# Gather pipelining in the embedding-row stage: completion semaphores per slot and field, and the waits of GpSimd and TensorE on them

A Trainium2 kernel in raw Bass, reviewed for correctness before it was run.

## The reference

~~~python
import numpy as np
import jax
import jax.numpy as jnp
def _softmax(x, axis=-1):
    return jax.nn.softmax(x, axis=axis)
def _gelu(x):
    return jax.nn.gelu(x, approximate=True)
def _silu(x):
    return jax.nn.silu(x)
def _sigmoid(x):
    return jax.nn.sigmoid(x)
def _layernorm(x, axis=-1, eps=1e-05):
    m = jnp.mean(x, axis=axis, keepdims=True)
    v = jnp.var(x, axis=axis, keepdims=True)
    return (x - m) / jnp.sqrt(v + eps)
def _scatter_add(tgt, idx, src, axis=0):
    return tgt.at[idx].add(src)
def _segment_sum(src, seg, n):
    return jax.ops.segment_sum(src, seg, n)
kernel_name = 'mk_dlrm_tower_d1_rec_r8_b513ad'
def setup_inputs(seed: int=0):
    np.random.seed(seed)
    _w = jnp.asarray
    def _rec_inputs():
        import jax
        import jax.numpy as jnp
        _tk = jax.random.key(seed)
        dense_ctx = jax.random.normal(jax.random.fold_in(_tk, 190), (2048, 16), jnp.float32)
        ids = jnp.stack([jax.random.randint(jax.random.fold_in(_tk, 200 + f), (2048,), 0, v, jnp.int32) for f, v in enumerate([125000, 125000, 125000, 1000, 1000, 1250, 1250, 12500, 1250, 12500, 1250, 1250, 1250, 1250, 1000, 1000, 12500, 12500, 12500, 1000, 1250, 1250, 12500, 1250, 1250, 1000, 12500, 1250, 1250, 1000, 1000, 1000, 1000, 1000, 1250, 1250, 1000, 1000, 1250, 1000])], axis=1)
        tbl_0 = 0.05 * jax.random.normal(jax.random.fold_in(_tk, 500 + 0), (125000, 64), jnp.float32)
        tbl_1 = 0.05 * jax.random.normal(jax.random.fold_in(_tk, 500 + 1), (125000, 64), jnp.float32)
        tbl_2 = 0.05 * jax.random.normal(jax.random.fold_in(_tk, 500 + 2), (125000, 64), jnp.float32)
        tbl_3 = 0.05 * jax.random.normal(jax.random.fold_in(_tk, 500 + 3), (1000, 64), jnp.float32)
        tbl_4 = 0.05 * jax.random.normal(jax.random.fold_in(_tk, 500 + 4), (1000, 64), jnp.float32)
        tbl_5 = 0.05 * jax.random.normal(jax.random.fold_in(_tk, 500 + 5), (1250, 64), jnp.float32)
        tbl_6 = 0.05 * jax.random.normal(jax.random.fold_in(_tk, 500 + 6), (1250, 64), jnp.float32)
        tbl_7 = 0.05 * jax.random.normal(jax.random.fold_in(_tk, 500 + 7), (12500, 64), jnp.float32)
        tbl_8 = 0.05 * jax.random.normal(jax.random.fold_in(_tk, 500 + 8), (1250, 64), jnp.float32)
        tbl_9 = 0.05 * jax.random.normal(jax.random.fold_in(_tk, 500 + 9), (12500, 64), jnp.float32)
        tbl_10 = 0.05 * jax.random.normal(jax.random.fold_in(_tk, 500 + 10), (1250, 64), jnp.float32)
        tbl_11 = 0.05 * jax.random.normal(jax.random.fold_in(_tk, 500 + 11), (1250, 64), jnp.float32)
        tbl_12 = 0.05 * jax.random.normal(jax.random.fold_in(_tk, 500 + 12), (1250, 64), jnp.float32)
        tbl_13 = 0.05 * jax.random.normal(jax.random.fold_in(_tk, 500 + 13), (1250, 64), jnp.float32)
        tbl_14 = 0.05 * jax.random.normal(jax.random.fold_in(_tk, 500 + 14), (1000, 64), jnp.float32)
        tbl_15 = 0.05 * jax.random.normal(jax.random.fold_in(_tk, 500 + 15), (1000, 64), jnp.float32)
        tbl_16 = 0.05 * jax.random.normal(jax.random.fold_in(_tk, 500 + 16), (12500, 64), jnp.float32)
        tbl_17 = 0.05 * jax.random.normal(jax.random.fold_in(_tk, 500 + 17), (12500, 64), jnp.float32)
        tbl_18 = 0.05 * jax.random.normal(jax.random.fold_in(_tk, 500 + 18), (12500, 64), jnp.float32)
        tbl_19 = 0.05 * jax.random.normal(jax.random.fold_in(_tk, 500 + 19), (1000, 64), jnp.float32)
        tbl_20 = 0.05 * jax.random.normal(jax.random.fold_in(_tk, 500 + 20), (1250, 64), jnp.float32)
        tbl_21 = 0.05 * jax.random.normal(jax.random.fold_in(_tk, 500 + 21), (1250, 64), jnp.float32)
        tbl_22 = 0.05 * jax.random.normal(jax.random.fold_in(_tk, 500 + 22), (12500, 64), jnp.float32)
        tbl_23 = 0.05 * jax.random.normal(jax.random.fold_in(_tk, 500 + 23), (1250, 64), jnp.float32)
        tbl_24 = 0.05 * jax.random.normal(jax.random.fold_in(_tk, 500 + 24), (1250, 64), jnp.float32)
        tbl_25 = 0.05 * jax.random.normal(jax.random.fold_in(_tk, 500 + 25), (1000, 64), jnp.float32)
        tbl_26 = 0.05 * jax.random.normal(jax.random.fold_in(_tk, 500 + 26), (12500, 64), jnp.float32)
        tbl_27 = 0.05 * jax.random.normal(jax.random.fold_in(_tk, 500 + 27), (1250, 64), jnp.float32)
        tbl_28 = 0.05 * jax.random.normal(jax.random.fold_in(_tk, 500 + 28), (1250, 64), jnp.float32)
        tbl_29 = 0.05 * jax.random.normal(jax.random.fold_in(_tk, 500 + 29), (1000, 64), jnp.float32)
        tbl_30 = 0.05 * jax.random.normal(jax.random.fold_in(_tk, 500 + 30), (1000, 64), jnp.float32)
        tbl_31 = 0.05 * jax.random.normal(jax.random.fold_in(_tk, 500 + 31), (1000, 64), jnp.float32)
        tbl_32 = 0.05 * jax.random.normal(jax.random.fold_in(_tk, 500 + 32), (1000, 64), jnp.float32)
        tbl_33 = 0.05 * jax.random.normal(jax.random.fold_in(_tk, 500 + 33), (1000, 64), jnp.float32)
        tbl_34 = 0.05 * jax.random.normal(jax.random.fold_in(_tk, 500 + 34), (1250, 64), jnp.float32)
        tbl_35 = 0.05 * jax.random.normal(jax.random.fold_in(_tk, 500 + 35), (1250, 64), jnp.float32)
        tbl_36 = 0.05 * jax.random.normal(jax.random.fold_in(_tk, 500 + 36), (1000, 64), jnp.float32)
        tbl_37 = 0.05 * jax.random.normal(jax.random.fold_in(_tk, 500 + 37), (1000, 64), jnp.float32)
        tbl_38 = 0.05 * jax.random.normal(jax.random.fold_in(_tk, 500 + 38), (1250, 64), jnp.float32)
        tbl_39 = 0.05 * jax.random.normal(jax.random.fold_in(_tk, 500 + 39), (1000, 64), jnp.float32)
        _rk = jax.random.fold_in(_tk, 7)
        W_top1 = 0.0354441 * jax.random.normal(jax.random.fold_in(_tk, 801), (796, 512), jnp.float32)
        W_top2 = 0.0441942 * jax.random.normal(jax.random.fold_in(_tk, 802), (512, 256), jnp.float32)
        W_top3 = 0.0625 * jax.random.normal(jax.random.fold_in(_tk, 803), (256, 1), jnp.float32)
        b_top1 = jnp.zeros((512,), jnp.float32)
        b_top2 = jnp.zeros((256,), jnp.float32)
        return (dense_ctx, ids, tbl_0, tbl_1, tbl_2, tbl_3, tbl_4, tbl_5, tbl_6, tbl_7, tbl_8, tbl_9, tbl_10, tbl_11, tbl_12, tbl_13, tbl_14, tbl_15, tbl_16, tbl_17, tbl_18, tbl_19, tbl_20, tbl_21, tbl_22, tbl_23, tbl_24, tbl_25, tbl_26, tbl_27, tbl_28, tbl_29, tbl_30, tbl_31, tbl_32, tbl_33, tbl_34, tbl_35, tbl_36, tbl_37, tbl_38, tbl_39, W_top1, b_top1, W_top2, b_top2, W_top3)
    dense_ctx, ids, tbl_0, tbl_1, tbl_2, tbl_3, tbl_4, tbl_5, tbl_6, tbl_7, tbl_8, tbl_9, tbl_10, tbl_11, tbl_12, tbl_13, tbl_14, tbl_15, tbl_16, tbl_17, tbl_18, tbl_19, tbl_20, tbl_21, tbl_22, tbl_23, tbl_24, tbl_25, tbl_26, tbl_27, tbl_28, tbl_29, tbl_30, tbl_31, tbl_32, tbl_33, tbl_34, tbl_35, tbl_36, tbl_37, tbl_38, tbl_39, W_top1, b_top1, W_top2, b_top2, W_top3 = _rec_inputs()
    def _L0_rec_setup():
        import jax, jax.numpy as jnp
        import numpy as np
        B, N, E = (1024, 40, 64)
        P = N * (N - 1) // 2
        def _pair_indices(n):
            row, col = ([], [])
            for i in range(n - 1):
                for j in range(i + 1, n):
                    row.append(i)
                    col.append(j)
            return (np.asarray(row), np.asarray(col))
        key = jax.random.key(seed)
        k1, k2 = jax.random.split(key)
        inputs = jax.random.normal(k1, (B, N, E), dtype=jnp.float32)
        std = float(np.sqrt(2.0 / (E + E)))
        param = jax.random.normal(k2, (E, P, E), dtype=jnp.float32) * std
        return {'inputs': inputs, 'param': param}
    _L0_rec_all = _L0_rec_setup()
    _L0_rec_in = {k: v for k, v in _L0_rec_all.items() if k in ('param',)}
    del _L0_rec_all
    return {'dense_ctx': dense_ctx, 'ids': ids, 'tbl_0': tbl_0, 'tbl_1': tbl_1, 'tbl_2': tbl_2, 'tbl_3': tbl_3, 'tbl_4': tbl_4, 'tbl_5': tbl_5, 'tbl_6': tbl_6, 'tbl_7': tbl_7, 'tbl_8': tbl_8, 'tbl_9': tbl_9, 'tbl_10': tbl_10, 'tbl_11': tbl_11, 'tbl_12': tbl_12, 'tbl_13': tbl_13, 'tbl_14': tbl_14, 'tbl_15': tbl_15, 'tbl_16': tbl_16, 'tbl_17': tbl_17, 'tbl_18': tbl_18, 'tbl_19': tbl_19, 'tbl_20': tbl_20, 'tbl_21': tbl_21, 'tbl_22': tbl_22, 'tbl_23': tbl_23, 'tbl_24': tbl_24, 'tbl_25': tbl_25, 'tbl_26': tbl_26, 'tbl_27': tbl_27, 'tbl_28': tbl_28, 'tbl_29': tbl_29, 'tbl_30': tbl_30, 'tbl_31': tbl_31, 'tbl_32': tbl_32, 'tbl_33': tbl_33, 'tbl_34': tbl_34, 'tbl_35': tbl_35, 'tbl_36': tbl_36, 'tbl_37': tbl_37, 'tbl_38': tbl_38, 'tbl_39': tbl_39, 'W_top1': W_top1, 'b_top1': b_top1, 'W_top2': W_top2, 'b_top2': b_top2, 'W_top3': W_top3, 'L0_rec_param': _L0_rec_in['param']}
def reference(dense_ctx, ids, tbl_0, tbl_1, tbl_2, tbl_3, tbl_4, tbl_5, tbl_6, tbl_7, tbl_8, tbl_9, tbl_10, tbl_11, tbl_12, tbl_13, tbl_14, tbl_15, tbl_16, tbl_17, tbl_18, tbl_19, tbl_20, tbl_21, tbl_22, tbl_23, tbl_24, tbl_25, tbl_26, tbl_27, tbl_28, tbl_29, tbl_30, tbl_31, tbl_32, tbl_33, tbl_34, tbl_35, tbl_36, tbl_37, tbl_38, tbl_39, W_top1, b_top1, W_top2, b_top2, W_top3, L0_rec_param):
    import jax
    import jax.numpy as jnp
    def _L0_rec_ref(inputs, param):
        import jax, jax.numpy as jnp
        import numpy as np
        B, N, E = (1024, 40, 64)
        P = N * (N - 1) // 2
        def _pair_indices(n):
            row, col = ([], [])
            for i in range(n - 1):
                for j in range(i + 1, n):
                    row.append(i)
                    col.append(j)
            return (np.asarray(row), np.asarray(col))
        n = inputs.shape[1]
        rowidx, colidx = _pair_indices(n)
        p = inputs[:, rowidx]
        q = inputs[:, colidx]
        out = jnp.einsum('bie,fie,bif->bi', p, param, q)
        return out[:, None, :]
    e = jnp.stack([tbl_0[ids[:, 0]], tbl_1[ids[:, 1]], tbl_2[ids[:, 2]], tbl_3[ids[:, 3]], tbl_4[ids[:, 4]], tbl_5[ids[:, 5]], tbl_6[ids[:, 6]], tbl_7[ids[:, 7]], tbl_8[ids[:, 8]], tbl_9[ids[:, 9]], tbl_10[ids[:, 10]], tbl_11[ids[:, 11]], tbl_12[ids[:, 12]], tbl_13[ids[:, 13]], tbl_14[ids[:, 14]], tbl_15[ids[:, 15]], tbl_16[ids[:, 16]], tbl_17[ids[:, 17]], tbl_18[ids[:, 18]], tbl_19[ids[:, 19]], tbl_20[ids[:, 20]], tbl_21[ids[:, 21]], tbl_22[ids[:, 22]], tbl_23[ids[:, 23]], tbl_24[ids[:, 24]], tbl_25[ids[:, 25]], tbl_26[ids[:, 26]], tbl_27[ids[:, 27]], tbl_28[ids[:, 28]], tbl_29[ids[:, 29]], tbl_30[ids[:, 30]], tbl_31[ids[:, 31]], tbl_32[ids[:, 32]], tbl_33[ids[:, 33]], tbl_34[ids[:, 34]], tbl_35[ids[:, 35]], tbl_36[ids[:, 36]], tbl_37[ids[:, 37]], tbl_38[ids[:, 38]], tbl_39[ids[:, 39]]], axis=1)
    z = _L0_rec_ref(e, L0_rec_param)
    z = z.reshape(z.shape[0], -1)
    h = jnp.concatenate([z, dense_ctx], axis=1)
    h = jnp.maximum(h @ W_top1 + b_top1, 0.0)
    h = jnp.maximum(h @ W_top2 + b_top2, 0.0)
    y = h @ W_top3
    return y
_drawn_inputs = setup_inputs
def setup_inputs(seed=0):
    import zlib
    import numpy as np
    out = dict(_drawn_inputs(seed))
    spreads = {'b_top1': (0.0, 0.1), 'b_top2': (0.0, 0.1)}
    factors = {}
    for name, (base, spread) in spreads.items():
        noise = np.random.default_rng([zlib.crc32(name.encode()), seed]).standard_normal(out[name].shape)
        drawn = base * np.exp(spread * noise) if base else spread * noise
        out[name] = jnp.asarray(drawn.astype(out[name].dtype))
    for name, factor in factors.items():
        out[name] = (out[name] * factor).astype(out[name].dtype)
    return out
~~~

## The kernel before

This version passed the check below.

~~~python
from contextlib import ExitStack
import concourse.bass as bass
from concourse import mybir
F32 = mybir.dt.float32
I32 = mybir.dt.int32
ALU = mybir.AluOpType
ACT = mybir.ActivationFunctionType
P = 128
E = 64
FIELDS = 40
BATCH = 2048
DENSE = 16
H1, H2 = 512, 256
TILES = FIELDS // 2
NB = 512
CHUNKS = BATCH // NB
BT = NB // P
UNITS = [(m, k) for m in range(TILES) for k in range(m + 1)]
NU = len(UNITS)
BLOCKS = [(u, jj, k == m) for u, (m, k) in enumerate(UNITS) for jj in ((0, 1) if k < m else (1,))]
NBLK = len(BLOCKS)
BLOCKS_OF = [[b for b, (v, _, _) in enumerate(BLOCKS) if v == u] for u in range(NU)]
ALL_UNITS = CHUNKS * NU
ALL_TILES = CHUNKS * TILES
LAST_ROW = NU - TILES
IDX = FIELDS * BT
PIECE = 15
NPIECE = NU // PIECE
PW = PIECE * P
W_SLOTS = 3
G_SLOTS = 8
RING = 7
PROD_SLOTS = 12
LAG = 3
SUMS = 16
COLS = 4
GROUPS = NBLK // SUMS
Z_FIRST = [0, 4, 8, 12, 16, 20, 23, 25]
ZT = len(Z_FIRST) - 1
Z_SLOTS = ZT + 2
DENSE_TILE = 5
DENSE_AT = (24, 56)
DENSE_PART = 8
HEAD_TILES = 4
TOWER_ROW = 7
KH1, KH2 = H1 // P, H2 // P
STEPS = KH1 + KH2 + 1
def pair(i, j):
    return i * FIELDS - i * (i + 1) // 2 + j - i - 1
def first_unit(m):
    return m * (m + 1) // 2
def z_tile_of(g):
    return max(t for t in range(ZT) if Z_FIRST[t] <= g)
def z_row(b):
    t = z_tile_of(b // SUMS)
    v = b - Z_FIRST[t] * SUMS
    return t, 32 * (v % COLS) + 2 * (v // COLS)
def prep_at(tile):
    c, m = divmod(tile, TILES)
    if c == 0 and m < HEAD_TILES + 1:
        return first_unit(m)
    if c == 0 and m < 10:
        return first_unit(m) - 2
    if m < HEAD_TILES:
        return (c - 1) * NU + LAST_ROW + 6 + 3 * m
    return c * NU + first_unit(m - 1) + 1
def group_at(group):
    c, g = divmod(group, GROUPS)
    return c * NU + BLOCKS[SUMS * g + SUMS - 1][0] + LAG
def groups_before(unit):
    c, u = divmod(unit, NU)
    return c * GROUPS + BLOCKS_OF[u][-1] // SUMS + 1
def step_at(c, s):
    return (c + 1) * NU + first_unit(TOWER_ROW + s) + 4
TILES_AT = {}
for _t in range(ALL_TILES):
    TILES_AT.setdefault(prep_at(_t), []).append(_t)
STEPS_AT = {step_at(_c, _s): (_c, _s) for _c in range(CHUNKS - 1) for _s in range(STEPS)}
def bank_plan():
    takers = []
    for unit in range(ALL_UNITS):
        takers += [("tile", t) for t in TILES_AT.get(unit, ())]
        if unit in STEPS_AT:
            c, s = STEPS_AT[unit]
            takers.append(("step", c * STEPS + s))
        takers += [("unit", unit)] * len(BLOCKS_OF[unit % NU])
    takers += [("step", (CHUNKS - 1) * STEPS + s) for s in range(STEPS)]
    banks, before, owner = {}, {}, [None] * RING
    for i, taker in enumerate(takers):
        banks.setdefault(taker, []).append(i % RING)
        before.setdefault(taker, []).append(owner[i % RING])
        owner[i % RING] = taker
    return banks, before
BANKS, BEFORE = bank_plan()
def bilinear_tower(nc, tables, idx, dense_t, weights, w1z, b1c, w2p, b2c, w3c, out):
    with ExitStack() as ctx:
        def sb(name, shape, dt=F32):
            return ctx.enter_context(nc.sbuf_tensor(name, shape, dt))
        def ps(name, shape):
            return ctx.enter_context(nc.psum_tensor(name, shape, F32))
        def sem(name):
            return ctx.enter_context(nc.semaphore(name))
        idx_all = sb("idx_all", [P, CHUNKS * IDX], I32)
        rows = sb("rows", [P, G_SLOTS, BT, 2 * E])
        e_t = sb("e_t", [P, TILES, NB])
        w = sb("w", [P, W_SLOTS, PW])
        prod = sb("prod", [P, PROD_SLOTS, 2, NB])
        z_t = sb("z_t", [P, Z_SLOTS, NB])
        w1 = sb("w1", [P, ZT * H1])
        w2 = sb("w2", [P, KH1, H2])
        w3 = sb("w3", [P, KH2])
        b1 = sb("b1", [P, KH1])
        b2 = sb("b2", [P, KH2])
        h1 = sb("h1", [P, KH1, NB])
        h2 = sb("h2", [P, KH2, NB])
        ident = sb("ident", [P, P])
        strip = sb("strip", [P, 62])
        y = h1[0:1, 0, :]
        ring = ps("ring", [P, RING, NB])
        z_ps = ps("z_ps", [P, NB])
        consts = sem("consts")
        strip_written = sem("strip_written")
        idx_in = sem("idx_in")
        mlp_in = sem("mlp_in")
        gathered = [sem(f"gathered{i}") for i in range(G_SLOTS)]
        w_in = [sem(f"w_in{i}") for i in range(W_SLOTS)]
        dense_in = sem("dense_in")
        transposed = sem("transposed")
        e_ready = sem("e_ready")
        t_ready = sem("t_ready")
        t_free = sem("t_free")
        summed = sem("summed")
        z_copied = sem("z_copied")
        step_ps = sem("step_ps")
        step_done = sem("step_done")
        y_out = sem("y_out")
        block = ctx.enter_context(nc.Block())
        @block.sync
        def _(sp):
            def load(piece):
                slot, n = piece % W_SLOTS, piece % NPIECE
                sp.dma_start(w[:, slot, :], weights[:, n * PW:(n + 1) * PW]).then_inc(w_in[slot], 16)
            sp.dma_start(idx_all[:, :IDX], idx[:, :IDX]).then_inc(idx_in, 16)
            load(0)
            sp.wait_ge(transposed, 1)
            sp.dma_start(idx_all[:, IDX:], idx[:, IDX:]).then_inc(idx_in, 16)
            for piece in range(1, W_SLOTS):
                load(piece)
            for dst, src in ((b1[:, :], b1c), (b2[:, :], b2c), (w3[:, :], w3c), (w2[:, :, :], w2p), (w1[:, :], w1z)):
                sp.dma_start(dst, src).then_inc(mlp_in, 16)
            for piece in range(W_SLOTS, CHUNKS * NPIECE):
                sp.wait_ge(t_ready, (piece - W_SLOTS + 1) * PIECE)
                load(piece)
        @block.gpsimd
        def _(pool):
            nc.gpsimd.memset(ident[:, :], 0.0).then_inc(consts, 1)
            pool.wait_ge(consts, 1)
            nc.gpsimd.affine_select(out=ident[:, :], in_=ident[:, :], compare_op=ALU.not_equal, fill=1.0,
                                    base=0, pattern=[[-1, P]], channel_multiplier=1).then_inc(consts, 1)
            pool.wait_ge(idx_in, 16)
            for tile in range(ALL_TILES):
                c, m = divmod(tile, TILES)
                slot = tile % G_SLOTS
                if tile == TILES:
                    pool.wait_ge(idx_in, 32)
                if tile >= G_SLOTS:
                    pool.wait_ge(transposed, tile - G_SLOTS + 1)
                for f in range(2):
                    for t in range(BT):
                        col = c * IDX + (m * 2 + f) * BT + t
                        nc.gpsimd.indirect_dma_start(
                            out=rows[:, slot, t, E * f:E * f + E], out_offset=None, in_=tables[m * 2 + f],
                            in_offset=bass.IndirectOffsetOnAxis(ap=idx_all[:, col:col + 1], axis=0),
                        ).then_inc(gathered[slot], 16)
                    if tile > 0 or f > 0:
                        pool.wait_ge(gathered[slot], 16 * (BT * (f + 1) + 2 * BT * (tile // G_SLOTS)))
        @block.scalar
        def _(act):
            def prepare(tile):
                c, m = divmod(tile, TILES)
                act.wait_ge(transposed, tile + 1)
                if c > 0:
                    act.wait_ge(t_free, (c - 1) * NU + LAST_ROW + m + 1)
                nc.scalar.activation(e_t[:, m, :], ring[:, BANKS["tile", tile][0], :], ACT.Copy).then_inc(e_ready, 1)
            def copy_z(c, t):
                slot = (c * ZT + t) % Z_SLOTS
                act.wait_ge(summed, c * GROUPS + Z_FIRST[t + 1])
                nc.scalar.activation(z_t[:, slot, :], z_ps[:, :], ACT.Copy).then_inc(z_copied, 1)
                if t == DENSE_TILE:
                    act.wait_ge(z_copied, c * ZT + t + 1)
                    for part, row in enumerate(DENSE_AT):
                        act.dma_start(z_t[row:row + DENSE_PART, slot, :],
                                      dense_t[DENSE_PART * part:DENSE_PART * part + DENSE_PART,
                                              c * NB:c * NB + NB]).then_inc(dense_in, 16)
            def finish_step(c, s):
                src = ring[:, BANKS["step", c * STEPS + s][0], :]
                act.wait_ge(step_ps, c * STEPS + s + 1)
                if s < KH1:
                    if s == 0 and c > 0:
                        act.wait_ge(y_out, 16 * c)
                    nc.scalar.activation(h1[:, s, :], src, ACT.Relu, bias=b1[:, s:s + 1]).then_inc(step_done, 1)
                elif s < KH1 + KH2:
                    h = s - KH1
                    nc.scalar.activation(h2[:, h, :], src, ACT.Relu, bias=b2[:, h:h + 1]).then_inc(step_done, 1)
                else:
                    nc.scalar.activation(y, src[0:1, :], ACT.Copy).then_inc(step_done, 1)
                    act.wait_ge(step_done, (c + 1) * STEPS)
                    act.dma_start(out[:, c * NB:c * NB + NB], y).then_inc(y_out, 16)
            mlp_waited = False
            for unit in range(ALL_UNITS + LAG + 1):
                c, u = divmod(unit, NU)
                for tile in TILES_AT.get(unit, ()):
                    prepare(tile)
                if 0 < c < CHUNKS:
                    if not mlp_waited:
                        act.wait_ge(mlp_in, 5 * 16)
                        mlp_waited = True
                    if unit in STEPS_AT:
                        finish_step(*STEPS_AT[unit])
                for done in (c - 1, c):
                    for t in range(ZT):
                        if 0 <= done < CHUNKS and group_at(done * GROUPS + Z_FIRST[t + 1] - 1) == unit:
                            if (done, t) != (CHUNKS - 1, ZT - 1):
                                copy_z(done, t)
            c = CHUNKS - 1
            copy_z(c, ZT - 1)
            for s in range(STEPS):
                finish_step(c, s)
            act.wait_ge(y_out, 16 * CHUNKS)
        @block.vector
        def _(dve):
            nc.vector.memset(strip[:, :], 0.0).then_inc(strip_written, 1)
            dve.wait_ge(strip_written, 1)
            nc.vector.memset(strip[0:E, 30:31], 1.0).then_inc(strip_written, 1)
            nc.vector.memset(strip[E:P, 31:32], 1.0).then_inc(strip_written, 1)
            for unit in range(ALL_UNITS):
                c, u = divmod(unit, NU)
                m, k = UNITS[u]
                dve.wait_ge(t_ready, unit + 1)
                if unit >= PROD_SLOTS:
                    dve.wait_ge(summed, groups_before(unit - PROD_SLOTS))
                dst, banks = prod[:, unit % PROD_SLOTS, :, :], BANKS["unit", unit]
                if k == m:
                    nc.vector.tensor_tensor(dst[:, 1, :], ring[:, banks[0], :], e_t[:, k, :],
                                            ALU.mult).then_inc(t_free, 1)
                elif banks[1] == banks[0] + 1:
                    nc.vector.tensor_tensor(dst, ring[:, banks[0]:banks[0] + 2, :],
                                            e_t[:, k, :].unsqueeze(1).broadcast_to([P, 2, NB]),
                                            ALU.mult).then_inc(t_free, 1)
                else:
                    nc.vector.tensor_tensor(dst[:, 0, :], ring[:, banks[0], :], e_t[:, k, :], ALU.mult)
                    nc.vector.tensor_tensor(dst[:, 1, :], ring[:, banks[1], :], e_t[:, k, :],
                                            ALU.mult).then_inc(t_free, 1)
        @block.tensor
        def _(pe):
            pe.wait_ge(consts, 2)
            pe.wait_ge(strip_written, 3)
            def take_bank(taker, i=0):
                before = BEFORE[taker][i]
                if before is not None and before not in BEFORE[taker][:i]:
                    kind, n = before
                    pe.wait_ge({"unit": t_free, "tile": e_ready, "step": step_done}[kind], n + 1)
                return ring[:, BANKS[taker][i], :]
            def transpose_tile(tile):
                slot = tile % G_SLOTS
                pe.wait_ge(gathered[slot], (tile // G_SLOTS + 1) * 2 * BT * 16)
                dst = take_bank(("tile", tile))
                for t in range(BT):
                    last = nc.tensor.transpose(dst[:, P * t:P * t + P], rows[:, slot, t, :], ident[:, :])
                last.then_inc(transposed, 1)
            def bilinear(unit):
                c, u = divmod(unit, NU)
                m, k = UNITS[u]
                piece = unit // PIECE
                slot, o = piece % W_SLOTS, unit % PIECE * P
                if k == 0:
                    pe.wait_ge(e_ready, c * TILES + m + 1)
                if unit % PIECE == 0:
                    pe.wait_ge(w_in[slot], 16 * (piece // W_SLOTS + 1))
                for i, jj in enumerate((0, 1) if k < m else (1,)):
                    field = slice(E * jj, E * jj + E)
                    last = nc.tensor.matmul(take_bank(("unit", unit), i), w[field, slot, o:o + P], e_t[field, m, :],
                                            start=True, stop=True)
                last.then_inc(t_ready, 1)
            def sum_group(group):
                c, g = divmod(group, GROUPS)
                t = z_tile_of(g)
                if g == Z_FIRST[t] and c * ZT + t > 0:
                    pe.wait_ge(z_copied, c * ZT + t)
                pe.wait_ge(t_free, group_at(group) - LAG + 1)
                for b in range(SUMS * g, SUMS * g + SUMS):
                    u, jj, _ = BLOCKS[b]
                    v = b - Z_FIRST[t] * SUMS
                    col, r = v % COLS, v // COLS
                    last = nc.tensor.matmul(z_ps[32 * col:32 * col + 32, :], strip[:, 30 - 2 * r:62 - 2 * r],
                                            prod[:, (c * NU + u) % PROD_SLOTS, jj, :], start=r == 0,
                                            stop=b + COLS >= Z_FIRST[t + 1] * SUMS)
                last.then_inc(summed, 1)
            def layer1(c, h, t, dst):
                return nc.tensor.matmul(dst, w1[:, t * H1 + P * h:t * H1 + P * h + P],
                                        z_t[:, (c * ZT + t) % Z_SLOTS, :], start=t == 0, stop=t == ZT - 1)
            def layer2(h, k, dst):
                return nc.tensor.matmul(dst, w2[:, k, P * h:P * h + P], h1[:, k, :], start=k == 0, stop=k == KH1 - 1)
            def layer3(k, dst):
                return nc.tensor.matmul(dst, w3[:, k:k + 1], h2[:, k, :], start=k == 0, stop=k == KH2 - 1)
            def tower_step(c, s):
                dst = take_bank(("step", c * STEPS + s))
                if s < KH1:
                    if s == 0:
                        pe.wait_ge(mlp_in, 5 * 16)
                        pe.wait_ge(z_copied, (c + 1) * ZT)
                        pe.wait_ge(dense_in, (c + 1) * 32)
                    for t in range(ZT):
                        last = layer1(c, s, t, dst)
                elif s < KH1 + KH2:
                    pe.wait_ge(step_done, c * STEPS + KH1)
                    for k in range(KH1):
                        last = layer2(s - KH1, k, dst)
                else:
                    pe.wait_ge(step_done, c * STEPS + KH1 + KH2)
                    for k in range(KH2):
                        last = layer3(k, dst[0:1, :])
                last.then_inc(step_ps, 1)
            group = 0
            for unit in range(ALL_UNITS):
                c = unit // NU
                for tile in TILES_AT.get(unit, ()):
                    transpose_tile(tile)
                if unit in STEPS_AT:
                    tower_step(*STEPS_AT[unit])
                bilinear(unit)
                while group < CHUNKS * GROUPS and group_at(group) <= unit:
                    sum_group(group)
                    group += 1
            c = CHUNKS - 1
            first = take_bank(("step", c * STEPS))
            pe.wait_ge(z_copied, c * ZT + ZT - 1)
            pe.wait_ge(dense_in, (c + 1) * 32)
            for t in range(ZT - 1):
                layer1(c, 0, t, first)
            while group < CHUNKS * GROUPS:
                sum_group(group)
                group += 1
            banks = [first] + [take_bank(("step", c * STEPS + s)) for s in range(1, KH1)]
            for s in range(1, KH1):
                for t in range(ZT - 1):
                    layer1(c, s, t, banks[s])
            pe.wait_ge(z_copied, (c + 1) * ZT)
            for s in range(KH1):
                layer1(c, s, ZT - 1, banks[s]).then_inc(step_ps, 1)
            banks = [take_bank(("step", c * STEPS + s)) for s in range(KH1, STEPS)]
            for k in range(KH1):
                pe.wait_ge(step_done, c * STEPS + k + 1)
                for h in range(KH2):
                    last = layer2(h, k, banks[h])
                    if k == KH1 - 1:
                        last.then_inc(step_ps, 1)
            for k in range(KH2):
                pe.wait_ge(step_done, c * STEPS + KH1 + k + 1)
                last = layer3(k, banks[KH2][0:1, :])
            last.then_inc(step_ps, 1)
def kernel(**inputs):
    import numpy as np
    import concourse.bacc as bacc
    from concourse.bass_utils import run_bass_kernel_spmd
    tables = [np.ascontiguousarray(inputs[f"tbl_{f}"]) for f in range(FIELDS)]
    ids = np.asarray(inputs["ids"]).reshape(CHUNKS, BT, P, FIELDS)
    idx = np.ascontiguousarray(ids.transpose(2, 0, 3, 1).reshape(P, CHUNKS * IDX))
    order = []
    for u, jj, half in BLOCKS:
        m, k = UNITS[u]
        j = 2 * m + jj
        order += [pair(2 * k, j), pair(2 * k, j) if half else pair(2 * k + 1, j)]
    param = np.asarray(inputs["L0_rec_param"])
    weights = np.zeros((P, NU, 2, E), param.dtype)
    for b, (u, jj, half) in enumerate(BLOCKS):
        weights[E * jj:E * jj + E, u, 0] = param[:, order[2 * b]]
        if not half:
            weights[E * jj:E * jj + E, u, 1] = param[:, order[2 * b + 1]]
    weights = weights.reshape(P, NU * P)
    w_top1 = np.asarray(inputs["W_top1"])
    w1z = np.zeros((ZT, P, H1), w_top1.dtype)
    for b, (u, jj, half) in enumerate(BLOCKS):
        t, r = z_row(b)
        w1z[t, r] = w_top1[order[2 * b]]
        if not half:
            w1z[t, r + 1] = w_top1[order[2 * b + 1]]
    w_dense = w_top1[FIELDS * (FIELDS - 1) // 2:]
    for part, row in enumerate(DENSE_AT):
        w1z[DENSE_TILE, row:row + DENSE_PART] = w_dense[DENSE_PART * part:DENSE_PART * part + DENSE_PART]
    arrays = {
        "idx": idx,
        "dense_t": np.ascontiguousarray(np.asarray(inputs["dense_ctx"]).T),
        "weights": weights,
        "w1z": np.ascontiguousarray(w1z.transpose(1, 0, 2).reshape(P, ZT * H1)),
        "b1c": np.ascontiguousarray(np.asarray(inputs["b_top1"]).reshape(H1 // P, P).T),
        "w2p": np.ascontiguousarray(np.asarray(inputs["W_top2"]).reshape(H1 // P, P, H2).transpose(1, 0, 2)),
        "b2c": np.ascontiguousarray(np.asarray(inputs["b_top2"]).reshape(H2 // P, P).T),
        "w3c": np.ascontiguousarray(np.asarray(inputs["W_top3"]).reshape(H2 // P, P).T),
    }
    nc = bacc.Bacc("TRN2", target_bir_lowering=False, num_devices=1)
    def dram(name, a):
        return nc.dram_tensor(name, a.shape, mybir.dt.from_np(a.dtype), kind="ExternalInput").ap()
    table_aps = [dram(f"tbl_{f}", a) for f, a in enumerate(tables)]
    aps = {name: dram(name, a) for name, a in arrays.items()}
    out = nc.dram_tensor("y_out_dram", (1, BATCH), F32, kind="ExternalOutput").ap()
    bilinear_tower(nc, table_aps, aps["idx"], aps["dense_t"], aps["weights"], aps["w1z"], aps["b1c"], aps["w2p"],
                   aps["b2c"], aps["w3c"], out)
    arrays.update({f"tbl_{f}": a for f, a in enumerate(tables)})
    r = run_bass_kernel_spmd(nc, [arrays], core_ids=[0])
    return r.results[0]["y_out_dram"].reshape(BATCH, 1)
~~~

## The change

The embedding gathers run in groups of four indirect DMAs per field, and GpSimd used to wait for each group to land before it issued the next. The change lets GpSimd issue one group ahead: it issues a field's gathers, then waits only for the group before it. To keep every wait exact while two groups are in flight, each row slot now has one semaphore per field. TensorE waits on both semaphores before it transposes the tile.

~~~diff
--- before.py
+++ after.py
@@ -121,9 +121,9 @@
         consts = sem("consts")
         strip_written = sem("strip_written")
         idx_in = sem("idx_in")
         mlp_in = sem("mlp_in")
-        gathered = [sem(f"gathered{i}") for i in range(G_SLOTS)]
+        gathered = [[sem(f"gathered{i}_{f}") for f in range(2)] for i in range(G_SLOTS)]
         w_in = [sem(f"w_in{i}") for i in range(W_SLOTS)]
         dense_in = sem("dense_in")
         transposed = sem("transposed")
         e_ready = sem("e_ready")
@@ -170,11 +170,12 @@
                         col = c * IDX + (m * 2 + f) * BT + t
                         nc.gpsimd.indirect_dma_start(
                             out=rows[:, slot, t, E * f:E * f + E], out_offset=None, in_=tables[m * 2 + f],
                             in_offset=bass.IndirectOffsetOnAxis(ap=idx_all[:, col:col + 1], axis=0),
-                        ).then_inc(gathered[slot], 16)
+                        ).then_inc(gathered[slot][f], 16)
                     if tile > 0 or f > 0:
-                        pool.wait_ge(gathered[slot], 16 * (BT * (f + 1) + 2 * BT * (tile // G_SLOTS)))
+                        done = tile if f > 0 else tile - 1
+                        pool.wait_ge(gathered[done % G_SLOTS][1 - f], 16 * BT * (done // G_SLOTS + 1))
         @block.scalar
         def _(act):
             def prepare(tile):
                 c, m = divmod(tile, TILES)
@@ -262,9 +263,10 @@
                     pe.wait_ge({"unit": t_free, "tile": e_ready, "step": step_done}[kind], n + 1)
                 return ring[:, BANKS[taker][i], :]
             def transpose_tile(tile):
                 slot = tile % G_SLOTS
-                pe.wait_ge(gathered[slot], (tile // G_SLOTS + 1) * 2 * BT * 16)
+                for f in range(2):
+                    pe.wait_ge(gathered[slot][f], (tile // G_SLOTS + 1) * BT * 16)
                 dst = take_bank(("tile", tile))
                 for t in range(BT):
                     last = nc.tensor.transpose(dst[:, P * t:P * t + P], rows[:, slot, t, :], ident[:, :])
                 last.then_inc(transposed, 1)
~~~

## The check

The check is the build for the chip, then a run in the instruction-level simulator with its race detector on. The run must end, and the outputs must be finite and agree with the reference within bounds. The ways it can end:

A. it passes
B. a data race: two accesses to the same memory (SBUF, PSUM or DRAM) that nothing orders, a PSUM bank conflict among them
C. a semaphore race: a wait that different increments can meet, or an increment or clear that is not ordered with a wait and can change what the wait sees
D. deadlock or hang: instructions wait on each other for ever, whether the build finds the cycle, the simulator stops, or the run times out
E. NaN or inf turns up in an output or on the way
F. wrong values: finite, but they differ from the reference by more than the check allows
G. a read of memory that was never written or still holds another tile's data, or an access out of bounds
H. the build refuses the kernel: no space, an operand or instruction that the hardware rules do not allow, or a check of the builder such as low-precision accumulation
I. the chip stops the program with an error

## The review, before the run

The change touches only the `gathered` semaphores, so the risks are ambiguous counts, reuse of `rows` slots, a wait cycle, and DMA queue depth.

**Counts per semaphore.** Each (tile, field) group issues BT = 4 gathers with `.then_inc(gathered[slot][f], 16)`, so one trip adds 64. There are 80 tiles over 8 slots, so each of the 16 semaphores ends at 640. TensorE waits for `(tile // G_SLOTS + 1) * BT * 16`, which is 64 for tiles 0–7, 128 for tiles 8–15 and 640 for tiles 72–79. Each is the exact total after that trip.

**GpSimd's lagged wait.**
- After (tile, 1), `done = tile` and the wait is on `gathered[tile % 8][0]`, the group just before.
- After (tile, 0), `done = tile - 1` and the wait is on `gathered[(tile - 1) % 8][1]`.
- At tile 8, f = 0, done = 7, so slot 7, field 1 must reach 64.
- At tile 8, f = 1, done = 8, so slot 0, field 0 must reach 128.
- Tile 0, f = 0 has no predecessor and is skipped.

**Can a different increment meet a wait?** While GpSimd waits for one group, the only other group in flight is the one just issued. It uses the other field of the same slot or field 0 of the next slot, so it always has its own semaphore. A single semaphore per slot would have been ambiguous here, because (tile, 1) could fill the count for (tile, 0).

The next increment of the same semaphore comes from tile + 8. GpSimd issues that only after `pool.wait_ge(transposed, tile - G_SLOTS + 1)`. The matching `transposed` increment follows TensorE's two `gathered` waits in program order. No later increment can overlap either engine's wait.

**`rows` reuse.** The gathers write disjoint slices `rows[:, slot, t, E * f:E * f + E]`. TensorE reads both halves only after the waits in `for f in range(2)`. Write after read and write after write on a slot both go through `transposed`. GpSimd no longer waits for a group before moving on, but nothing downstream relied on that, because TensorE waits for the full sums itself.

**Last group.** GpSimd's own loop has no wait for (79, 1), but TensorE does wait for it, and the output depends on it.

**Deadlock.** Tile T's gathers need the transposes of tile T − 8, the index load and earlier gathers. The second index DMA waits for `transposed` ≥ 1, which needs only tile 0. GpSimd blocks at tile 20 for `idx_in` 32, and tile 0's gathers were issued long before. If GpSimd waits for `transposed` ahead of tile T + 1, (T, 1) is already issued and completes without it. No cycle appears.

**Queue depth.** This deserves the least trust. GpSimd now holds up to 8 indirect DMAs of 128 rows in flight throughout, against 4 in the old steady state. The old code already issued eight with no wait between at tile 0, since `if tile > 0 or f > 0` skipped the first wait. The new peak is also eight: four pending, then four more, then a wait for the older four.

By the Trainium skill's page "DMA: Bandwidth & Descriptors", a 128-partition transfer costs about nine descriptors per engine per side. Eight gathers come to about 72, against the 1,024 sixteen-byte descriptors that 16 KiB holds.

**Indices and `idx_all`.** Unchanged: the table, offset column and destination expressions are the same, and both index waits remain.

**Semaphore number.** Eight more, roughly 33 in all, far below 256.

**PSUM, numerics, dtypes.** The bank plan, accumulation groups, `e_t` reuse and tower are untouched. All are ordered by semaphores and not by gather timing, so earlier arrival of rows cannot expose a new ordering.

**Python scope.** `done` and `f` are local to their functions. The nested list is indexed with two subscripts at all three kinds of use.

Chances: A 0.94, B 0.01, C 0.02, D 0.01, E 0.00, F 0.005, G 0.005, H 0.005, I 0.005.
Forecast: A.

## The result

The version passed the check. It also gave the right result on a Trainium2 chip.

## An earlier try

An earlier version of this change failed with a semaphore race:

~~~text
SemaphoreRace: Pool (I-203) waits for semaphore $104 gathered0 >= 64, which can be met by Pool (I-179) (incremented it to 16), Pool (I-182) (incremented it to 32), Pool (I-185) (incremented it to 48), Pool (I-188) (incremented it to 64) and also by Pool (I-191) (incremented it to 80), Pool (I-194) (incremented it to 96), Pool (I-197) (incremented it to 112), Pool (I-200) (incremented it to 128): on hardware the wait may pass after either.
~~~

From that version to this one:

~~~diff
--- before.py
+++ after.py
@@ -122,7 +122,7 @@
         strip_written = sem("strip_written")
         idx_in = sem("idx_in")
         mlp_in = sem("mlp_in")
-        gathered = [sem(f"gathered{i}") for i in range(G_SLOTS)]
+        gathered = [[sem(f"gathered{i}_{f}") for f in range(2)] for i in range(G_SLOTS)]
         w_in = [sem(f"w_in{i}") for i in range(W_SLOTS)]
         dense_in = sem("dense_in")
         transposed = sem("transposed")
@@ -171,11 +171,10 @@
                         nc.gpsimd.indirect_dma_start(
                             out=rows[:, slot, t, E * f:E * f + E], out_offset=None, in_=tables[m * 2 + f],
                             in_offset=bass.IndirectOffsetOnAxis(ap=idx_all[:, col:col + 1], axis=0),
-                        ).then_inc(gathered[slot], 16)
+                        ).then_inc(gathered[slot][f], 16)
                     if tile > 0 or f > 0:
                         done = tile if f > 0 else tile - 1
-                        pool.wait_ge(gathered[done % G_SLOTS],
-                                     16 * (BT * (2 - f) + 2 * BT * (done // G_SLOTS)))
+                        pool.wait_ge(gathered[done % G_SLOTS][1 - f], 16 * BT * (done // G_SLOTS + 1))
         @block.scalar
         def _(act):
             def prepare(tile):
@@ -265,7 +264,8 @@
                 return ring[:, BANKS[taker][i], :]
             def transpose_tile(tile):
                 slot = tile % G_SLOTS
-                pe.wait_ge(gathered[slot], (tile // G_SLOTS + 1) * 2 * BT * 16)
+                for f in range(2):
+                    pe.wait_ge(gathered[slot][f], (tile // G_SLOTS + 1) * BT * 16)
                 dst = take_bank(("tile", tile))
                 for t in range(BT):
                     last = nc.tensor.transpose(dst[:, P * t:P * t + P], rows[:, slot, t, :], ident[:, :])
~~~

## Why

**The group wait on GpSimd.** The code issues four gathers for one field and then waits for the four issued before them, so up to eight indirect DMAs are in flight. Two groups in flight always sit on different semaphores. After (tile, 1) the wait is on field 0 of the same slot. After (tile, 0) it is on field 1 of the slot before. The line is `pool.wait_ge(gathered[done % G_SLOTS][1 - f], 16 * BT * (done // G_SLOTS + 1))`.

The earlier try decides this point. It had the same lag of one group but one semaphore per slot. In the message `gathered0` starts from nothing: I-179 to I-188 raise it to 64, I-191 to I-200 raise it to 128, and I-203 waits for 64. Counted from the first increment, these are the four gathers of tile 0 field 0, the four of field 1, and the wait after them. Any four of the eight completions could fill 64.

The original passed with one semaphore per slot because its wait after tile 0 field 1 was for 128, the sum of all eight. From then on only one group was in flight at each wait. So the single semaphore became ambiguous only once the lag was added.

**Four gathers on one semaphore.** Within a group the four DMAs still share a semaphore. That is exact because both engines wait only for the whole sum: 64 per round, 640 after the tenth.

**The next round.** The same semaphore rises again at tile + 8. GpSimd issues that only after `pool.wait_ge(transposed, tile - G_SLOTS + 1)`. TensorE raises `transposed` after both of its `gathered` waits, and GpSimd's own wait for a group comes earlier in its program, so no increment of a later round can meet a wait of an earlier one. The same chain protects `rows` from being overwritten while it is being transposed.

**The read of `rows`.** GpSimd's wait alone does not order TensorE's read, before the change or after it, so TensorE must wait itself. It does: `pe.wait_ge(gathered[slot][f], (tile // G_SLOTS + 1) * BT * 16)` in a loop over `f`. Waiting for field 0 only would leave nothing ordering field 1's half of each row before the transpose (not run).

**The round number.** The count uses `done // G_SLOTS`. With `tile // G_SLOTS`, tile 8 at f = 0 would ask 128 of `gathered[7][1]`, whose second group belongs to tile 15. GpSimd would then wait for gathers that it issues itself further on, and hang (not run).

**What is not settled.** In the earlier try TensorE still waited for 128, the full sum for tile 0, so the ambiguous wait seems to have been only a throttle on GpSimd. Whether it would ever have given wrong numbers is not run. Nothing shown gives a time, so any gain in speed is open too. The limit on gathers in flight is not probed beyond eight.

## On a chip

A simulator pass leaves open in what order the gathers land on the real DMA engines and whether the GpSimd descriptor rings carry eight indirect DMAs throughout; the chip gave the right result, though one such run cannot show that every order of landing is safe. That safety rests on the code, which waits only for full sums, in line with the Trainium skill's page "DMA: Bandwidth & Descriptors", where a count short of the full one does not say which bytes have landed.

## The review in hindsight

The forecast was right. The deciding step asked which other group is in flight while GpSimd waits, and found that it "always has its own semaphore". The review also named the rejected alternative: "A single semaphore per slot would have been ambiguous here, because (tile, 1) could fill the count for (tile, 0)." That is the race that the earlier try met. The step to the next round through `transposed` closed the remaining way for a foreign increment to meet a wait.

One argument was weaker than it looked. The estimate of "about 72" descriptors against 1,024 takes the figure for a plain 128-partition transfer and treats 16 KiB as one ring, while these are indirect DMAs and nothing shown gives their descriptor count or how many descriptors one engine's ring holds. The sounder support stood in the paragraph before it: at tile 0 the old code had already issued eight gathers with no wait between them.

## What to carry to other kernels

When a wait is moved back so that one more group of DMAs is in flight, list for each wait every increment of its semaphore that may be issued before the wait passes. It is then enough that each wait asks for their whole sum and that the next use of the same semaphore is held back by something that follows every wait on the round before, here `transposed` for TensorE's waits and program order for GpSimd's.
